# A change to a kernel

A Trainium2 kernel in raw Bass. Each change is traced through the code before it is run; then its result is given, and at the end why.

## The inputs

The reference program's inputs, by name, type and shape:

~~~text
x: float32 [1250, 768]
src: int32 [41250]
dst: int32 [41250]
L0_gnn_W: float32 [768, 768]
L0_gnn_b: float32 [768]
L1_gnn_W1: float32 [768, 1024]
L1_gnn_a_src1: float32 [4, 256]
L1_gnn_a_dst1: float32 [4, 256]
L1_gnn_b1: float32 [1024]
L1_gnn_g1: float32 [1024]
L1_gnn_be1: float32 [1024]
L1_gnn_Wr1: float32 [768, 1024]
L1_gnn_br1: float32 [1024]
L1_gnn_W2: float32 [1024, 768]
L1_gnn_a_src2: float32 [1, 768]
L1_gnn_a_dst2: float32 [1, 768]
L1_gnn_b2: float32 [768]
L1_gnn_g2: float32 [768]
L1_gnn_be2: float32 [768]
L1_gnn_Wr2: float32 [1024, 768]
L1_gnn_br2: float32 [768]
~~~

## The kernel

This version passes the check below. Parts that the changes do not touch are left out, as marked.

~~~python
from contextlib import ExitStack
import concourse.bass as bass
from concourse import mybir
P = 128
N = 1250
T = -(-N // P)
NP = T * P
LAST = N - (T - 1) * P
E = 41250
ET = -(-E // P)
D = 768
KD = D // P
H, HID = 4, 256
HC = H * HID
KH = HC // P
HS = HID + 2
XS = D + 2
WSCALE = 64.0
LN_EPS = 1e-5
SOFTMAX_EPS = 1e-16
SLOPE = 0.2
NEG_BIG = -3e38
WD = 16
NB = NP // WD
SUBS = P // WD
G = 6
GP = G // 2
KSLOTS, CSLOTS = 4, 3
ETP = -(-ET // G) * G
IOTAS = 8
TAIL = 1
PACK = 10
W_LAG = 2
def pieces_until(b):
    return max(0, min(b + 1 - W_LAG, KD)) if b < SUBS else KD + (b + 1 - SUBS) * (T - 1) * KD // (NB - SUBS)
G_SHIFT = 18
G_INVERSE = -(-2 ** G_SHIFT // G)
EG = -(-ET // P)
KS = 2 * NP
PAD_DST = 2000
RANGE_BIG = 1024.0
# ... lines 42 to 44 left out
PSLOTS = 5
ESLOTS = 3
EVICT_AT = 3
LN_AT, LN_STEP = 5, 7
TR_AFTER, LOW_AFTER = 3, 10
# ... lines 50 to 53 left out
HALVES = T // C1
E2SLOTS, F2SLOTS = 4, 2
AHEAD = 2
PAIRS = 3
R2_AFTER = {0: 3, 4: 4, 7: 5, 10: 6, 13: 7, 16: 8, 19: 9}
KB = 1024
def gnn_program(nc, x, src, dst, W0, b0, W1, a_src1, a_dst1, b1, g1, be1, Wr1, br1,
                W2, a_src2, a_dst2, b2, g2, be2, Wr2, br2, out):
    dt = mybir.dt
    f32, f16, bf16, i32, i16, u16 = dt.float32, dt.float16, dt.bfloat16, dt.int32, dt.int16, dt.uint16
    ALU, AX, ACT = mybir.AluOpType, mybir.AxisListType, mybir.ActivationFunctionType
    ds = bass.ds
    bytes_of = {f32: 4, i32: 4, f16: 2, bf16: 2, i16: 2, u16: 2}
    with ExitStack() as ctx:
        def sem(name):
            return ctx.enter_context(nc.semaphore(name))
        ARENA = 207 * KB
        arena = ctx.enter_context(nc.sbuf_tensor("arena", [P, ARENA // 4], f32))
        psum = ctx.enter_context(nc.psum_tensor("psum", [P, 8 * 512], f32))
# ... lines 73 to 88 left out
        def small(shape, dtype, parts=P):
            nonlocal pos
            v = at(pos, shape, dtype, parts)
            n = 1
            for s in shape:
                n *= s
            pos += -(-n * bytes_of[dtype] // 4) * 4
            return v
        ident = small([P], f32)
# ... lines 98 to 133 left out
        par_rows = at(4 * KB, [4, HC], f32)
        CT = at(20 * KB, [T, NP], u16)
# ... lines 136 to 145 left out
        RING = G * (T * WD + P) * 2
# ... lines 147 to 149 left out
        KEY_IO = 4 * T * WD
# ... lines 151 to 177 left out
        h_sb = at(156 * KB, [T, D], f32)
        y0 = at(186 * KB, [2, D], f32)
        x1_sb = x_sb
        neg = at(70 * KB, [T, NP], bf16)
        x1t_hi = at(95 * KB, [KD, NP], f16)
        x1t_lo = at(110 * KB, [KD, NP], f16)
        w1_hi = at(156 * KB, [KD, HC], f16)
        w1_lo = at(168 * KB, [KD, HC], f16)
        wst1 = [at(b * KB, [HC], f32) for b in (192, 196, 200)]
        xl_pairs = [at(b * KB, [2, T, HS], f32) for b in (45, 186)]
        xl = [xl_pairs[h // 2][:, h % 2] for h in range(H)]
# ... lines 189 to 230 left out
        r2_ld = [at(107 * KB, [D], f32), at(110 * KB, [D], f32)]
        def bank(i, n=512, parts=P):
            return psum[0:parts, 512 * i:512 * i + n]
        p_key, p_lo3, p_min, p_max, p_rng = bank(4, EG * P), bank(5, EG * P), bank(6, EG * P, NB), bank(7, EG * P, NB), bank(4, 2 * NB, 1)
        p_c = [bank(4 + i, T * WD) for i in range(CSLOTS)]
        p_deg, p_flag = bank(7, 2 * T), psum[0:1, 512 * 7 + 32:512 * 7 + 33]
        p_neg = [psum[:, 512 * i:512 * i + NP // 2].bitcast(f16) for i in (4, 2)]
        p_out = [psum[:, 1024 * i:1024 * i + D] for i in range(2)]
        p_tr = [psum[:, 3072:3072 + D], psum[:, 0:D]]
        p_rows = bank(1, P, 80)
        p_x = [psum[:, 1024 + 1024 * i:2048 + 1024 * i] for i in range(2)]
        p_att = psum[:, 0:512 * C1].rearrange("p (j n) -> p j n", j=C1)
        p_h = psum[:, 512 * 6:512 * 8]
# ... lines 244 to 246 left out
        x1_d = nc.dram_tensor("x1_scratch", [T, P, D], f32).ap()
        r1_d = nc.dram_tensor("r1_scratch", [T, P, HC], f32).ap()
        r2_d = nc.dram_tensor("r2_scratch", [T, P, D], f32).ap()
        neg_d = nc.dram_tensor("neg_scratch", [P, T * NP], bf16).ap()
        as_d = nc.dram_tensor("as_scratch", [8 * NP], f32).ap()
        uv_d = nc.dram_tensor("uv_scratch", [8 * NP], f32).ap()
        def everywhere(row):
            return row.rearrange("(a n) -> a n", a=1).to_broadcast([P, row.shape[0]])
        S = {n: sem(n) for n in """
# ... lines 256 to 274 left out
            def steps_done(new=0):
                nonlocal here
                here += new
                return here + before
            def enter_loop(i, steps):
                nonlocal before
                outside = (here, before)
                before = before + i * steps
                return outside
            def leave_loop(outside, rounds, steps):
                nonlocal here, before
                assert here - outside[0] == steps, (here - outside[0], steps)
                here, before = outside[0] + rounds * steps, outside[1]
            return steps_done, enter_loop, leave_loop
        X1_ORDER = [s for i in range(T) for s in [("tr", t) for t in (2 * i, 2 * i + 1) if t < T] + [("xl", i)]]
        W_ROWS = [(W0, KD), (W1, KD), (Wr1, KD), (W2, KH), (Wr2, KH)]
        W_FIRST = [sum(k for _, k in W_ROWS[:i]) for i in range(5)]
        W_STAGE = [wst0, wst1, wstr1, wst2, wstr2]
        W_PARTS = [[[hi[:, k, :] for k in range(kn)], [lo[:, k, :] for k in range(kn)]]
                   for hi, lo, kn in ((w0_hi, w0_lo, KD), (w1_hi, w1_lo, KD), (wr1_hi, wr1_lo, KD))] + [
                       [[w2[k][:, m, :] for k in range(KH)] for m in range(2)], [wr2_hi, wr2_lo]]
        @block.sync
        def _(sp):
# ... lines 298 to 304 left out
            def weights(i, ks=None):
                for k in ks if ks is not None else range(W_ROWS[i][1]):
                    q = W_FIRST[i] + k
                    slots = len(W_STAGE[i])
                    before = q - (slots if k >= slots else 6)
                    if before >= 0:
                        sp.wait_ge(S["w_hi"], before + 1)
                        sp.wait_ge(S["w_lo"], before + 1)
                    sp.dma_start(W_STAGE[i][k % slots], W_ROWS[i][0][k * P:(k + 1) * P, :]).then_inc(S[f"w_in{q % 6}"], 16)
            for t in range(T):
# ... lines 315 to 318 left out
                else:
                    sp.wait_ge(S["pads"], 3)
                    sp.dma_start(x_sb[0:LAST, t, :], x[t * P:N, :]).then_inc(S[f"x_in{t}"], 16)
            sp.wait_ge(S["h_done"], T)
            weights(1)
            for t in range(T):
                sp.wait_ge(S["x1_ok"], t + 1)
                sp.dma_start(x1_d[t], x1_sb[:, t, :]).then_inc(S["x1_out"], 16)
            sp.wait_ge(S["neg_ok"], T)
            sp.dma_start(neg_d, neg.rearrange("p t n -> p (t n)")).then_inc(S["neg_out"], 16)
            sp.wait_ge(S["x1_out"], 16 * T)
            sp.wait_ge(S["x1_tr"], T)
            weights(2)
            def rows(c, h):
                sp.wait_ge(S["uv_free"], c * H + h + 1)
                for part in range(2):
                    sp.dma_start(uv_row[h % 2][part],
                                 everywhere(uv_d[(part * H + h) * NP + c * W1C:(part * H + h) * NP + (c + 1) * W1C])).then_inc(S[f"uvr{h % 2}"], 16)
# ... lines 337 to 348 left out
            def residual(t):
                if t >= 2:
                    sp.wait_ge(S["h1_ok"], t - 1)
                sp.dma_start(r_ld[t % 2], r1_d[t]).then_inc(S[f"r_in{t % 2}"], 16)
# ... lines 353 to 429 left out
            def param(name, row, slot, n=HC):
                pool.dma_start(par_rows[:, slot, 0:n], everywhere(row)).then_inc(S[name], 16)
# ... lines 432 to 490 left out
            def root(n, js):
                pool.wait_ge(S["ln2_var"], n + 1)
                pool.wait_ge(S["ln2_rstd"], n + 1)
                pool.tensor_tensor(rstd2[:, js], veps2[:, js], half[:, js], ALU.pow).then_inc(S["ln2_rstd"], 1)
# ... lines 495 to 501 left out
        def _(pe):
# ... lines 503 to 513 left out
            def transposes(t):
                pe.wait_ge(S[f"x_in{t}"], 16)
                if t >= 2:
                    pe.wait_ge(S["h_read"], t - 1)
                else:
                    pe.wait_ge(S["ident_ok"], 4)
                for k in range(KD):
                    last = pe.transpose(p_out[t % 2][:, k * P:(k + 1) * P], x_sb[:, t, k * P:(k + 1) * P], ident)
                last.then_inc(S["x_tr"], 1)
# ... lines 523 to 528 left out
            def product(o, lhs, rhs, t, kn, width, ks=None, begun=False):
                for k in ks or range(kn):
                    for n, part in enumerate(lhs):
                        for m, w in enumerate(rhs[:2 - n]):
                            for a in range(0, width, 512):
                                b = min(a + 512, width)
                                ins = pe.matmul(o[:, a:b], part[:, k, ds(t * P, P)], w[:, k, a:b],
                                                start=(not begun and k == 0 and n == 0 and m == 0), stop=(k == kn - 1 and n == 1))
                return ins
            def project_nodes(t, k):
                if t == 0:
                    pe.wait_ge(S["w_lo"], k + 1)
                if k == 0:
                    pe.wait_ge(S["xt_lo_ok"], t + 1)
                last = product(p_out[t % 2], (xt_hi, xt_lo), (w0_hi, w0_lo), t, KD, D, [k])
                if k == KD - 1:
                    last.then_inc(S["h_done"], 1)
            rounds = pe.alloc_register("pe_rounds")
            counts = [pe.alloc_register(f"pe_groups{i}") for i in range(KSLOTS)]
            def count_block(b):
                slot, o = b % KSLOTS, p_c[b % CSLOTS]
                pe.reg_load(rounds, n_groups[0:1, b:b + 1])
                end = pe.snap(rounds, min_val=1, max_val=ETP // G)
                if b >= CSLOTS:
                    pe.wait_ge(S["blk_free"], b - CSLOTS + 1)
                pe.matmul(o, zero_h[:, 0:P], zero_h, start=True, stop=False)
                with pe.Fori(0, end):
                    pe.wait_ge(S[f"keys_ready{slot}"], counts[slot])
                    for i in range(G):
                        last = pe.matmul(o, ring_lo[slot][:, i // 2, :, i % 2], ring_key[slot][:, i // 2, :, i % 2],
                                         start=False, stop=False)
                    last.then_inc(S[f"keys_free{slot}"], 1)
                    pe.reg_add(counts[slot], counts[slot], 1)
                t, row = b // SUBS, b % SUBS * WD
                pe.matmul(o[:, t * WD:(t + 1) * WD], ident_w[0:WD, P - WD - row:2 * P - WD - row], ident_h[0:WD, 0:WD],
                          start=False, stop=True).then_inc(S["blk_done"], 1)
            def degrees(t):
                for n, made in ((0, "blk_free"), (1, "clo_ok")):
                    pe.wait_ge(S[made], t + 1 if n else (t + 1) * SUBS)
                    for k in range(T):
                        c = c_lo[:, t, k, :] if n else c_hi[:, k, t * P:(t + 1) * P]
                        last = pe.matmul(p_deg[:, n * T + t:n * T + t + 1], c, ones_h[:, 0:1], start=(k == 0), stop=(k == T - 1))
                last.then_inc(S["deg_done"], 1)
            pe.wait_ge(S["ranges_i"], 1)
            pe.wait_ge(S["iotas"], IOTAS)
            for i in range(KSLOTS):
                pe.sem_inc(S[f"keys_free{i}"], 1)
                pe.reg_mov(counts[i], 2)
            for b in range(NB):
                count_block(b)
                t, j = b // SUBS, b % SUBS
                if j == 0 and 1 <= t < T - 1:
                    transposes(t + 1)
                for q in range(pieces_until(b - 1) if b else 0, pieces_until(b)):
                    project_nodes(q // KD, q % KD)
                if j == SUBS - 1 and 1 <= t <= T - TAIL:
                    degrees(t - 1)
            for t in range(T - TAIL, T):
                degrees(t)
            pe.wait_ge(S["over_ok"], 1)
            pe.matmul(p_flag, over, ones_f, start=True, stop=True).then_inc(S["flag_done"], 1)
            pe.wait_ge(S["flag_ok"], 1)
            big = pe.alloc_register("big_counts")
            pe.reg_load(big, flag_i[0:1, 0:1])
            pe.sem_inc(S["gcn_read"], 2)
            with pe.Fori(0, T // 2) as i:
                for par in range(2):
                    t = i * 2 + par
                    pe.wait_ge(S["gcn_read"], t + 1)
                    def aggregate(counts, k, low=False):
                        for n, part in enumerate((hs_hi, hs_lo)):
                            for a, b in ((0, 512), (512, D)):
                                ins = pe.matmul(p_out[par][:, a:b], counts, part[:, k, a:b],
                                                start=(not low and k == 0 and n == 0),
                                                stop=(not low and k == T - 1 and n == 1))
                        return ins
                    for k in range(T - 1):
                        pe.wait_ge(S["hs_lo_ok"], k + 1)
                        aggregate(c_hi[:, k, ds(t * P, P)], k)
                    pe.wait_ge(S["hs_lo_ok"], T)
                    with pe.If_ne(big, 0):
                        for k in range(T):
                            aggregate(c_lo[:, ds(t, 1), k, :].rearrange("p a n -> p (a n)"), k, True)
                    aggregate(c_hi[:, T - 1, ds(t * P, P)], T - 1).then_inc(S["gcn_done"], 1)
            def masks():
                pe.wait_ge(S["gcn_read"], T + 2)
                for t in range(T):
                    if t >= 2:
                        pe.wait_ge(S["neg_ok"], t - 1)
                    for k in range(T):
                        last = pe.transpose(p_neg[t % 2][:, k * P:(k + 1) * P], c_hi[:, k, t * P:(t + 1) * P], ident_h)
                    last.then_inc(S["neg_tr"], 1)
                pe.wait_ge(S["neg_ok"], T)
            pe.wait_ge(S["gcn_read"], T + 1)
            pe.sem_inc(S["x1t_lo_ok"], 2)
            pe.sem_inc(S["xl_read"], 2)
            for what, t in X1_ORDER:
                if what == "tr":
                    pe.wait_ge(S["x1_ok"], t + 1)
                    pe.wait_ge(S["x1t_lo_ok"], t + 1)
                    for k in range(KD):
                        last = pe.transpose(p_tr[t % 2][:, k * P:(k + 1) * P], x1_sb[:, t, k * P:(k + 1) * P], ident)
                    last.then_inc(S["x1_tr"], 1)
                    if t == 1:
                        masks()
                else:
                    pe.wait_ge(S["w_lo"], W_FIRST[2])
                    pe.wait_ge(S["x1t_lo_ok"], t + 3)
                    pe.wait_ge(S["xl_read"], t + 1)
                    product(p_x[t % 2], (x1t_hi, x1t_lo), (w1_hi, w1_lo), t, KD, HC).then_inc(S["xl_done"], 1)
            pe.wait_ge(S["w_lo"], W_FIRST[3])
            pe.wait_ge(S["br1_ok"], 8)
            for t in range(T):
                o = p_x[t % 2]
                if t < 2:
                    pe.wait_ge(S["xl_read"], T + 1 + t)
                else:
                    pe.wait_ge(S["r1_read"], t - 1)
                if t == T - 1:
                    pe.wait_ge(S["uv_ok"], 1)
                    pe.transpose(p_rows, uv.rearrange("p a t -> p (a t)"), ident).then_inc(S["uv_tr"], 1)
                for a in (0, 512):
                    pe.matmul(o[:, a:a + 512], ones_row, br1_parts[:, a:a + 512], start=True, stop=False)
                product(o, (x1t_hi, x1t_lo), (wr1_hi, wr1_lo), t, KD, HC, range(KD // 2), True)
                if t == 0:
                    pe.wait_ge(S["as_ok"], 1)
                    pe.transpose(p_rows, asd.rearrange("p a t -> p (a t)"), ident).then_inc(S["as_tr"], 1)
                product(o, (x1t_hi, x1t_lo), (wr1_hi, wr1_lo), t, KD, HC, range(KD // 2, KD), True).then_inc(S["r1_done"], 1)
            pe.wait_ge(S["uv_rows"], 1)
            pe.wait_ge(S["xl_ones"], 2)
            def product2(o, t, rhs, ks=range(KH)):
                for k in ks:
                    for n, part in enumerate((h1t_hi[t], h1t_lo[t])):
                        for m, w in enumerate(rhs[:2 - n]):
                            for a, b in ((0, 512), (512, D)):
                                ins = pe.matmul(o[:, a:b], part[:, k, :], w[k][:, a:b],
                                                start=(k == 0 and n == 0 and m == 0), stop=(k == KH - 1 and n == 1))
                return ins
            def xl2_tile(t):
                pe.wait_ge(S["h1t_lo_ok"], t + 1)
                if t >= 2:
                    pe.wait_ge(S["xl2_lo_ok"], t - 1)
                product2(p_x[t % 2], t, W_PARTS[3]).then_inc(S["xl2_done"], 1)
            def h1_transposes(t):
                pe.wait_ge(S["h1_ok"], t + 1)
                if t:
                    pe.wait_ge(S["h1t_lo_ok"], t)
                for k in range(KH):
                    last = pe.transpose(p_h[:, k * P:(k + 1) * P], att[t][:, k * P:(k + 1) * P], ident)
                last.then_inc(S["h1_tr"], 1)
            def attend1(n):
                ch, k = n // T, n % T
                pe.wait_ge(S["pf_ok"], n + 1)
                for j in range(C1):
                    if k == 0 and ch:
                        pe.wait_ge(S["att_read"], (ch - 1) * C1 + j + 1)
                    elif k == 0 and j in (2, 4):
                        pe.wait_ge(S["r1_read"], T - 2 + j // 2)
                    last = pe.matmul(p_att[:, j, 0:HID + 1], pf[n % PSLOTS][:, j * P:(j + 1) * P],
                                     xl[ch % H][:, k, 0:HID + 1], start=(k == 0), stop=(k == T - 1))
                last.then_inc(S["p_free"], 1)
# ... lines 690 to 701 left out
            def rows_of(column, tiles, o):
                for i, t in enumerate(tiles):
                    last = pe.matmul(o[:, i * P:(i + 1) * P], column[:, t:t + 1].to_broadcast([P, P]), ident, start=True, stop=True)
                return last
            pe.wait_ge(S["w_lo"], W_FIRST[4] + KH)
            for t in range(T):
# ... lines 708 to 716 left out
                elif t in (3, 4):
# ... lines 718 to 721 left out
                    for part in range(2):
                        last = rows_of(uv[:, part, :], range(half * C1, (half + 1) * C1), p_row2[part])
                    last.then_inc(S["uv2_rows"], 1)
                product2(p_x[t % 2], t, W_PARTS[4], range(KH // 2, KH)).then_inc(S["r2_done"], 1)
            pe.wait_ge(S["xl2_ones"], 1)
            pe.wait_ge(S["uvr2"], 2 * HALVES)
            for t in range(T):
# ... lines 729 to 733 left out
                for part in (((512, D), (0, 512)) if t == T - 1 else (None,)):
                    for k in range(T):
# ... lines 736 to 738 left out
                        for m, (p, xl2, ones) in enumerate(((pp_hi, xl2_hi, 1), (pp_hi, xl2_lo, 0), (pp_lo, xl2_hi, 1))):
                            for a, b in ((part,) if part else ((0, 512), (512, D))):
                                b += ones if b == D else 0
                                last = pe.matmul(p_att2[c % 2][:, j, a:b], p[n][:, t % C1 * P:(t % C1 + 1) * P], xl2[:, k, a:b],
                                                 start=(k == 0 and m == 0), stop=(k == T - 1 and m == 2))
                    last.then_inc(S["att2_done"], 1)
        @block.scalar
        def _(act):
            def cast(out_, in_, signal, scale=1.0):
                act.activation(out_, in_, ACT.Copy, scale=scale).then_inc(signal, 1)
            def weights(i, ks=None):
                for k in ks if ks is not None else range(W_ROWS[i][1]):
                    q = W_FIRST[i] + k
                    act.wait_ge(S[f"w_in{q % 6}"], 16 * (q // 6 + 1))
                    cast(W_PARTS[i][0][k], W_STAGE[i][k % len(W_STAGE[i])], S["w_hi"], WSCALE)
            def xt_high(t):
                act.wait_ge(S["x_tr"], t + 1)
                cast(xt_hi[:, :, t * P:(t + 1) * P], p_out[t % 2].rearrange("p (k n) -> p k n", k=KD), S["xt_hi_ok"])
            xt_high(0)
            xt_high(1)
            weights(0)
            for b in range(NB):
                t, j = b // SUBS, b % SUBS
                act.wait_ge(S["blk_done"], b + 1)
                for m, signal in ((CT, "ct_ok"), (c_hi, "blk_free")):
                    cast(m[:, :, b * WD:(b + 1) * WD], p_c[b % CSLOTS].rearrange("p (k j) -> p k j", k=T), S[signal])
                if j == 0 and 1 <= t < T - 1:
                    xt_high(t + 1)
                if j == SUBS - 1:
                    act.wait_ge(S["h_done"], t + 1)
                    cast(h_sb[:, t, :], p_out[t % 2], S["h_read"], 1 / WSCALE)
            act.wait_ge(S["h_read"], T)
            act.wait_ge(S["dinv_ok"], 2)
            for t in range(T):
                act.activation(hs_hi[:, t, :], h_sb[:, t, :], ACT.Copy, scale=dinv[:, t:t + 1]).then_inc(S["hs_hi_ok"], 1)
            act.wait_ge(S["hs_lo_ok"], T)
            weights(1)
            for what, t in X1_ORDER:
                if what == "tr":
                    act.wait_ge(S["x1_tr"], t + 1)
                    cast(x1t_hi[:, :, t * P:(t + 1) * P], p_tr[t % 2].rearrange("p (k n) -> p k n", k=KD), S["x1t_hi_ok"])
                else:
                    weights(2, WR1_AT.get(t, ()))
            act.sem_inc(S["uv_free"], 2)
            def r1_evict(t):
                act.wait_ge(S["r1_done"], t + 1)
                if t >= 2:
                    act.wait_ge(S[f"r1_out{t % 2}"], 16 * (t // 2))
                cast(r_st[t % 2], p_x[t % 2], S["r1_read"], 1 / WSCALE)
            act.wait_ge(S["xl_done"], T)
            for t in range(T - 1):
                r1_evict(t)
            def xl2_high(t):
                act.wait_ge(S["xl2_done"], t + 1)
                cast(xl2_hi[:, t, 0:D], p_x[t % 2][:, 0:D], S["xl2_hi_ok"], 1 / WSCALE)
            def h1_high(t):
                act.wait_ge(S["h1_tr"], t + 1)
                cast(h1t_hi[t], p_h.rearrange("p (k n) -> p k n", k=KH), S["h1t_hi_ok"])
            def evict(ch):
                act.wait_ge(S["rsum_ok"], ch + 1)
                for j in range(C1):
                    act.activation(att[ch // H * C1 + j][:, ch % H * HID:(ch % H + 1) * HID], p_att[:, j, 0:HID], ACT.Copy,
                                   scale=rsum[:, j:j + 1]).then_inc(S["att_read"], 1)
            def exps(n):
                ch, k, s = n // T, n % T, n % ESLOTS
                if k == EVICT_AT and ch:
                    evict(ch - 1)
                if k == 0:
                    act.wait_ge(S[f"uvr{ch % 2}"], (ch // 2 + 1) * 32)
                if n >= ESLOTS:
                    act.wait_ge(S["pf_ok"], n - ESLOTS + 1)
                for e, row, a in ((e1, uv_row[ch % 2][0], asd), (e2, uv_row[ch % 2][1], as_s)):
                    act.activation(e[s], row, ACT.Exp, bias=a[:, ch % H, k:k + 1]).then_inc(S["ex_ok"], 1)
# ... lines 812 to 839 left out
            def shift_rows(half):
                act.wait_ge(S["uv2_rows"], half + 1)
                for part, row in enumerate((u2_row, v2_row)):
                    cast(row[:, half * W2C:(half + 1) * W2C], p_row2[part], S["uvr2"])
            def exps2(n):
                half, k = n // T, n % T
                if k == 0:
                    act.wait_ge(S["uvr2"], 2 * (half + 1))
                if n >= E2SLOTS:
                    act.wait_ge(S["pl2_ok"], n - E2SLOTS + 1)
                if n >= F2SLOTS:
                    act.wait_ge(S["g2_ok"], n - F2SLOTS + 1)
                for e, row, a in ((ee1[n % E2SLOTS], u2_row, asd), (ee2[n % F2SLOTS], v2_row, as_s)):
                    act.activation(e, row[:, half * W2C:(half + 1) * W2C], ACT.Exp, bias=a[:, 0, k:k + 1]).then_inc(S["ex2_ok"], 1)
            def high2(n):
                if n == T:
                    act.wait_ge(S["r2_done"], C1)
                elif n == T + 8:
                    act.wait_ge(S["r2_done"], T)
                act.wait_ge(S["pf2_ok"], n + 1)
                cast(pp_hi[n], ee1[n % E2SLOTS], S["ph2_ok"])
# ... lines 861 to 870 left out
        def _(dve):
            steps_done, enter_loop, leave_loop = step_count()
            def weights(i, ks=None):
                for k in ks if ks is not None else range(W_ROWS[i][1]):
                    q = W_FIRST[i] + k
                    dve.wait_ge(S[f"w_in{q % 6}"], 16 * (q // 6 + 1))
                    dve.wait_ge(S["w_hi"], q + 1)
                    dve.scalar_tensor_tensor(W_PARTS[i][1][k], W_STAGE[i][k % len(W_STAGE[i])], WSCALE, W_PARTS[i][0][k],
                                             ALU.mult, ALU.subtract).then_inc(S["w_lo"], 1)
# ... lines 880 to 943 left out
            def xt_low(t):
                dve.wait_ge(S["xt_hi_ok"], t + 1)
                cols = slice(t * P, (t + 1) * P)
                dve.tensor_tensor(xt_lo[:, :, cols], p_out[t % 2].rearrange("p (k n) -> p k n", k=KD), xt_hi[:, :, cols],
                                  ALU.subtract).then_inc(S["xt_lo_ok"], 1)
            dve.wait_ge(S["dve"], steps_done())
            dve.wait_ge(S["ranges_i"], 1)
# ... lines 951 to 955 left out
            def one_hots(b):
# ... lines 957 to 961 left out
                with dve.Fori(first, end, G) as tile:
                    g = nc.s_assert_within(tile, 0, 2 * ETP - G, skip_runtime_bounds_check_because="the loop ends at 2 ETP at most, in steps of G from its start")
                    def pairs(v, width):
                        return v[:, ds(g, G)].rearrange("p (a c) -> p a c", c=2).unsqueeze(2).to_broadcast([P, GP, width, 2])
                    dve.wait_ge(S[f"keys_free{slot}"], counts[slot])
                    dve.tensor_tensor(ring_lo[slot], lo_io.unsqueeze(1).to_broadcast([P, GP, P, 2]), pairs(lo_s, P), ALU.is_equal)
                    dve.tensor_tensor(ring_key[slot], key_io[b % SUBS].unsqueeze(1).to_broadcast([P, GP, T * WD, 2]),
                                      pairs(keys, T * WD), ALU.is_equal).then_inc(S[f"keys_ready{slot}"], 1)
                    dve.reg_add(counts[slot], counts[slot], 1)
            def low_counts(t):
                dve.wait_ge(S["blk_free"], (t + 1) * SUBS)
                cols = slice(t * P, (t + 1) * P)
                dve.tensor_tensor(c_lo[:, t], CT[:, :, cols], c_hi[:, :, cols], ALU.subtract).then_inc(S["clo_ok"], 1)
            for b in range(NB):
                t, j = b // SUBS, b % SUBS
# ... lines 977 to 980 left out
                    xt_low(b)
                elif b < W_LAG + KD:
                    weights(0, [b - W_LAG])
                if j == SUBS // 2 and t + 1 < T:
                    dve.wait_ge(S["blk_done"], t * SUBS)
                    dve.tensor_scalar(key_s[(t + 1) % 2], key_s[t % 2], float(-P), None, ALU.add).then_inc(S["key_shift"], 1)
                if j == SUBS // 2 + 1 and 1 <= t < T - 1:
                    xt_low(t + 1)
                if j == SUBS // 2 + 2 and 1 <= t <= T - TAIL:
                    low_counts(t - 1)
            for t in range(T - TAIL, T):
                low_counts(t)
            dve.wait_ge(S["deg_done"], T)
            dve.tensor_copy(deg_hi, p_deg[:, 0:T]).then_inc(S["dve"], 1)
# ... lines 995 to 998 left out
            dve.wait_ge(S["dve"], steps_done(1))
            dve.tensor_reduce(over, zz[:, 0, :], axis=AX.X, op=ALU.max).then_inc(S["over_ok"], 1)
            dve.wait_ge(S["flag_done"], 1)
            dve.tensor_copy(flag_i[0:1], p_flag).then_inc(S["flag_ok"], 1)
            dve.wait_ge(S["dinv_ok"], 2)
            for t in range(T):
                dve.wait_ge(S["hs_hi_ok"], t + 1)
                dve.scalar_tensor_tensor(hs_lo[:, t, :], h_sb[:, t, :], dinv[:, t:t + 1], hs_hi[:, t, :],
                                         ALU.mult, ALU.subtract).then_inc(S["hs_lo_ok"], 1)
            def moments(y, width, signal):
                for m in range(2):
                    ins = dve.bn_stats(stats[:, m, :], y[:, m * width // 2:(m + 1) * width // 2])
                ins.then_inc(S["dve"], 1)
                dve.wait_ge(S["dve"], steps_done(1))
                dve.bn_aggr(mv, stats.rearrange("p a b -> p (a b)")).then_inc(S["dve"], 1)
                dve.wait_ge(S["dve"], steps_done(1))
                dve.tensor_scalar(veps, mv[:, 1:2], LN_EPS, None, ALU.add).then_inc(signal, 1)
            dve.wait_ge(S["par_b0"], 16)
            for t in range(T):
                xt, y = x_sb[:, t, :], y0[:, t % 2, :]
                dve.wait_ge(S["gcn_done"], t + 1)
                dve.scalar_tensor_tensor(y, p_out[t % 2], dinv[:, t:t + 1], xt, ALU.mult, ALU.add).then_inc(S["gcn_read"], 1)
                dve.wait_ge(S["gcn_read"], t + 3)
                dve.tensor_tensor(y, y, par_rows[:, 2, 0:D], ALU.add).then_inc(S["dve"], 1)
                dve.wait_ge(S["dve"], steps_done(1))
                moments(y, D, S["gcn_var"])
                dve.wait_ge(S["gcn_rstd"], t + 2)
                dve.tensor_scalar(xt, y, mv[:, 0:1], rstd, ALU.subtract, ALU.mult).then_inc(S["x1_ok"], 1)
                dve.wait_ge(S["x1_ok"], t + 1)
                if 2 <= t < 2 + KD:
                    weights(1, [t - 2])
            def masks():
                for t in range(T):
                    dve.wait_ge(S["neg_tr"], t + 1)
                    dve.tensor_scalar(neg[:, t, :], p_neg[t % 2], 0.0, NEG_BIG, ALU.is_equal, ALU.mult).then_inc(S["neg_ok"], 1)
            def max_as(row, col, t, out_, mask):
                dve.wait_ge(S["dve"], steps_done() - 1)
                dve.tensor_tensor_reduce(out=out_, in0=mask, in1=row, scale=1.0, scalar=NEG_BIG,
                                         op0=ALU.add, op1=ALU.max, accum_out=mx[:, col, t:t + 1]).then_inc(S["dve"], 1)
                steps_done(1)
            def project(t, heads, width, psum_, junk_, rows=(0, 1)):
                if t:
                    dve.wait_ge(S["dve"], steps_done())
                for j in range(2 * heads):
                    a = slice(j % heads * width, (j % heads + 1) * width)
                    ins = dve.tensor_tensor_reduce(out=junk_[:, j, :], in0=psum_[:, a], in1=par_rows[:, rows[j // heads], a], scale=1.0,
                                                   scalar=0.0, op0=ALU.mult, op1=ALU.add, accum_out=asd_w[:, j, t:t + 1])
                ins.then_inc(S["dve"], 1)
                steps_done(1)
            dve.wait_ge(S["par_a1s"], 16)
            dve.wait_ge(S["par_a1d"], 16)
            for what, t in X1_ORDER:
                if what == "tr":
                    dve.wait_ge(S["x1t_hi_ok"], t + 1)
                    dve.tensor_tensor(x1t_lo[:, :, t * P:(t + 1) * P], p_tr[t % 2].rearrange("p (k n) -> p k n", k=KD),
                                      x1t_hi[:, :, t * P:(t + 1) * P], ALU.subtract).then_inc(S["x1t_lo_ok"], 1)
                    if t == 1:
                        masks()
                else:
                    dve.wait_ge(S["xl_done"], t + 1)
                    project(t, H, HID, p_x[t % 2], a_junk)
                    if t == 0:
                        dve.wait_ge(S["par_b1"], 16)
                    for i, pair in enumerate(xl_pairs):
                        cols = slice(2 * i * HID, 2 * (i + 1) * HID)
                        ins = dve.scalar_tensor_tensor(pair[:, :, t, 0:HID], p_x[t % 2][:, cols].rearrange("p (h n) -> p h n", h=2), 1 / WSCALE,
                                                       par_rows[:, 2, cols].rearrange("p (h n) -> p h n", h=2), ALU.mult, ALU.add)
                    ins.then_inc(S["xl_read"], 1)
                    weights(2, WR1_AT.get(t, ()))
            dve.wait_ge(S["dve"], steps_done())
            dve.tensor_scalar(asd, asd_w, 1 / WSCALE, None, ALU.mult).then_inc(S["as_ok"], 1)
            dve.wait_ge(S["as_ok"], 1)
            dve.tensor_scalar(as_s, asd[:, 0:H, :], SLOPE, None, ALU.mult).then_inc(S["dve"], 1)
            dve.wait_ge(S["dve"], steps_done(1))
            dve.wait_ge(S["as_tr"], 1)
            dve.tensor_copy(rows_sb, p_rows).then_inc(S["as_rows"], 1)
            dve.wait_ge(S["xl_done"], T)
            for t in range(T):
                second = t // (T // 2)
# ... lines 1078 to 1086 left out
            def shifts(heads, signal):
                ad, z, m = asd[:, heads:2 * heads, :], zz[:, 0:heads, :], mm[:, 0:heads, :]
                dve.tensor_tensor(z, mx[:, 0:heads, :], ad, ALU.add).then_inc(S["dve"], 1)
                dve.wait_ge(S["dve"], steps_done(1))
                dve.scalar_tensor_tensor(m, z, SLOPE, z, ALU.mult, ALU.max).then_inc(S["dve"], 1)
                dve.wait_ge(S["dve"], steps_done(1))
                dve.tensor_tensor(uv[:, 0:heads, :], ad, m, ALU.subtract).then_inc(S["dve"], 1)
                dve.wait_ge(S["dve"], steps_done(1))
                dve.scalar_tensor_tensor(uv[:, heads:2 * heads, :], ad, SLOPE, m, ALU.mult, ALU.subtract).then_inc(signal, 1)
            shifts(H, S["uv_ok"])
            dve.wait_ge(S["uv_tr"], 1)
            dve.wait_ge(S["as_dram"], 16)
            dve.tensor_copy(rows_sb, p_rows).then_inc(S["uv_rows"], 1)
            def xl2_low(t):
                dve.wait_ge(S["xl2_hi_ok"], t + 1)
                if t == 0:
                    dve.wait_ge(S["par_a2s"], 16)
                    dve.wait_ge(S["par_a2d"], 16)
                project(t, 1, D, p_x[t % 2], a2_junk, rows=(3, 2))
                dve.scalar_tensor_tensor(xl2_lo[:, t, 0:D], p_x[t % 2][:, 0:D], 1 / WSCALE, xl2_hi[:, t, 0:D],
                                         ALU.mult, ALU.subtract).then_inc(S["xl2_lo_ok"], 1)
            def sums(ch):
                dve.wait_ge(S["p_free"], (ch + 1) * T)
                dve.tensor_scalar(ssum, p_att[:, :, HID:HID + 1].rearrange("p j n -> p (j n)"), SOFTMAX_EPS, None, ALU.add).then_inc(S["dve"], 1)
                dve.wait_ge(S["dve"], steps_done(1))
                if ch:
                    dve.wait_ge(S["att_read"], ch * C1)
                dve.reciprocal(rsum, ssum).then_inc(S["rsum_ok"], 1)
# ... lines 1115 to 1128 left out
            def norm_start(t):
                y = att[t]
                dve.wait_ge(S["att_read"], (t // C1 * H + H - 1) * C1 + t % C1 + 1)
                moments(y, HC, S["ln_var"])
                dve.scalar_tensor_tensor(y, y, mv[:, 0:1], par_rows[:, 1, :], ALU.subtract, ALU.mult).then_inc(S["dve"], 1)
                steps_done(1)
            def norm_end(t):
                y = att[t]
                dve.wait_ge(S["ln_rstd"], t + 2)
                dve.wait_ge(S["dve"], steps_done())
                dve.scalar_tensor_tensor(y, y, rstd, par_rows[:, 0, :], ALU.mult, ALU.add).then_inc(S["dve"], 1)
                dve.wait_ge(S["dve"], steps_done(1))
                dve.wait_ge(S[f"r_in{t % 2}"], (t // 2 + 1) * 16)
                dve.scalar_tensor_tensor(y, y, 0.0, r_ld[t % 2], ALU.max, ALU.add).then_inc(S["h1_ok"], 1)
            def h1_low(t):
                dve.wait_ge(S["h1t_hi_ok"], t + 1)
                dve.tensor_tensor(h1t_lo[t], p_h.rearrange("p (k n) -> p k n", k=KH), h1t_hi[t], ALU.subtract).then_inc(S["h1t_lo_ok"], 1)
# ... lines 1146 to 1179 left out
            def max2(first, end):
                for i in range(first, end):
                    dve.wait_ge(S[f"neg_in{i}"], 16)
                    max_as(as2_row, 0, i, junk2[i % 2], neg2[i])
            def xb_sum(t):
                dve.wait_ge(S[f"xb_in{t % 2}"], 16 * (t // 2 + 1))
                dve.tensor_tensor(xb_ld[t % 2], xb_ld[t % 2], par_rows[:, 3, 0:D], ALU.add).then_inc(S["dve"], 1)
                dve.wait_ge(S["dve"], steps_done(1))
            def r2_evict(t):
                dve.wait_ge(S["r2_done"], t + 1)
                if t >= 2:
                    dve.wait_ge(S[f"r2_out{t % 2}"], 16 * (t // 2))
                dve.scalar_tensor_tensor(r2_st[t % 2], p_x[t % 2][:, 0:D], 1 / WSCALE, xb_ld[t % 2],
                                         ALU.mult, ALU.add).then_inc(S["r2_sb"], 1)
# ... lines 1194 to 1209 left out
            def low2(n):
                dve.wait_ge(S["ph2_ok"], n + 1)
                dve.tensor_tensor(pp_lo[n], ee1[n % E2SLOTS], pp_hi[n], ALU.subtract).then_inc(S["pl2_ok"], 1)
# ... lines 1213 to 1228 left out
            LAST_CUTS = (0, 512, D)
            def spread(j, part, ends):
                for m in part:
                    ins = dve.bn_stats(stats2[:, j, m * 6:(m + 1) * 6], y2[j][:, ends[m]:ends[m + 1]])
                return ins
            def moments2(js, pieces):
                for j in js:
                    ins = dve.bn_aggr(mv2[:, j, :], stats2[:, j, 0:6 * pieces])
                ins.then_inc(S["dve"], 1)
                dve.wait_ge(S["dve"], steps_done(1))
                dve.tensor_scalar(veps2[:, js[0]:js[-1] + 1], mv2[:, js[0]:js[-1] + 1, 1:2].rearrange("p j a -> p (j a)"), LN_EPS, None,
                                  ALU.add).then_inc(S["ln2_var"], 1)
            HALF_CUTS = (0, D // 2, D)
# ... lines 1242 to 1297 left out
_INS = ["x", "src", "dst", "L0_gnn_W", "L0_gnn_b", "L1_gnn_W1", "L1_gnn_a_src1", "L1_gnn_a_dst1", "L1_gnn_b1",
        "L1_gnn_g1", "L1_gnn_be1", "L1_gnn_Wr1", "L1_gnn_br1", "L1_gnn_W2", "L1_gnn_a_src2", "L1_gnn_a_dst2",
        "L1_gnn_b2", "L1_gnn_g2", "L1_gnn_be2", "L1_gnn_Wr2", "L1_gnn_br2"]
def kernel(**inputs):
# ... lines 1302 to 1307 left out
    for name in _INS:
        a = _np.ascontiguousarray(inputs[name])
        arrays[f"in_{name}_dram"] = a
        args.append(nc.dram_tensor(f"in_{name}_dram", a.shape, _mybir.dt.from_np(a.dtype), kind="ExternalInput").ap())
    out = nc.dram_tensor("out_dram", (N, D), _mybir.dt.float32, kind="ExternalOutput").ap()
# ... lines 1313 to 1316 left out
~~~

## The check

Each version is built for the chip and then run in the instruction-level simulator with its race detector on. The run must end, and the outputs must be finite and agree with the reference within bounds. A version can fail by a data race, a semaphore race, a deadlock, NaN or inf, wrong values, a read of memory that it has not written, or a refusal by the build. The simulator fills memory that was never written with NaN and refuses most reads of bytes that still belong to an earlier tile. The race detector takes semaphore waits and drains, with what follows from them, as order. Queue order serves between TensorE's matmuls and transposes, except in the row-tile case below; on another engine it does not order a compute instruction's write after an earlier compute instruction's read, whatever the distance. It also counts as data races, when nothing orders them, two engines on one PSUM bank and 32-partition quadrant, reads included; two matmuls from different row tiles of one tiling mode into one bank and quadrant; and two Pool instructions in which different Q7 cores both read or both write the same 16 partitions, the cores being counted from each operand's start partition. A wait on an engine's compute instruction covers its earlier compute instructions. Most reads of SBUF or PSUM bytes last written under another tensor's name are refused, padding included.

## Change 1, to the kernel above

~~~diff
--- before.py
+++ after.py
@@ -31,8 +31,10 @@
 TAIL = 1
 PACK = 10
 W_LAG = 2
+HELD = 5
+HS_FIRST = 3
 def pieces_until(b):
-    return max(0, min(b + 1 - W_LAG, KD)) if b < SUBS else KD + (b + 1 - SUBS) * (T - 1) * KD // (NB - SUBS)
+    return max(0, min(b + 1 - W_LAG, KD)) if b < SUBS else KD + (b + 1 - SUBS) * ((T - 1) * KD - HELD) // (NB - SUBS)
 G_SHIFT = 18
 G_INVERSE = -(-2 ** G_SHIFT // G)
 EG = -(-ET // P)
@@ -234,7 +236,7 @@
         p_key, p_lo3, p_min, p_max, p_rng = bank(4, EG * P), bank(5, EG * P), bank(6, EG * P, NB), bank(7, EG * P, NB), bank(4, 2 * NB, 1)
         p_c = [bank(4 + i, T * WD) for i in range(CSLOTS)]
         p_deg, p_flag = bank(7, 2 * T), psum[0:1, 512 * 7 + 32:512 * 7 + 33]
-        p_neg = [psum[:, 512 * i:512 * i + NP // 2].bitcast(f16) for i in (4, 2)]
+        p_neg = [psum[:, 512 * i:512 * i + NP // 2].bitcast(f16) for i in (6, 0)]
         p_out = [psum[:, 1024 * i:1024 * i + D] for i in range(2)]
         p_tr = [psum[:, 3072:3072 + D], psum[:, 0:D]]
         p_rows = bank(1, P, 80)
@@ -286,7 +288,10 @@
                 assert here - outside[0] == steps, (here - outside[0], steps)
                 here, before = outside[0] + rounds * steps, outside[1]
             return steps_done, enter_loop, leave_loop
-        X1_ORDER = [s for i in range(T) for s in [("tr", t) for t in (2 * i, 2 * i + 1) if t < T] + [("xl", i)]]
+        X1_ORDER = [("tr", 0), ("tr", 1)]
+        X1_ORDER += [s for k in range(KD) for s in [("part", 0, k)] + ([("neg", k - 3)] if k >= 3 else [])] + [("xl", 0)]
+        X1_ORDER += [s for k in range(KD) for s in [("part", 1, k)] + [[("neg", 3)], [("tr", 2)], [("neg", 4), ("tr", 3)], [("neg", 5), ("neg", 6)], [("neg", 7)], [("neg", 8), ("neg", 9)]][k]] + [("xl", 1)]
+        X1_ORDER += [s for i in range(2, T) for s in [("tr", t) for t in (2 * i, 2 * i + 1) if t < T] + [("xl", i)]]
         W_ROWS = [(W0, KD), (W1, KD), (Wr1, KD), (W2, KH), (Wr2, KH)]
         W_FIRST = [sum(k for _, k in W_ROWS[:i]) for i in range(5)]
         W_STAGE = [wst0, wst1, wstr1, wst2, wstr2]
@@ -585,6 +590,8 @@
                     degrees(t - 1)
             for t in range(T - TAIL, T):
                 degrees(t)
+            for q in range(T * KD - HELD, T * KD):
+                project_nodes(q // KD, q % KD)
             pe.wait_ge(S["over_ok"], 1)
             pe.matmul(p_flag, over, ones_f, start=True, stop=True).then_inc(S["flag_done"], 1)
             pe.wait_ge(S["flag_ok"], 1)
@@ -610,29 +617,40 @@
                         for k in range(T):
                             aggregate(c_lo[:, ds(t, 1), k, :].rearrange("p a n -> p (a n)"), k, True)
                     aggregate(c_hi[:, T - 1, ds(t * P, P)], T - 1).then_inc(S["gcn_done"], 1)
-            def masks():
-                pe.wait_ge(S["gcn_read"], T + 2)
-                for t in range(T):
-                    if t >= 2:
-                        pe.wait_ge(S["neg_ok"], t - 1)
+            pe.wait_ge(S["gcn_read"], T + 1)
+            pe.sem_inc(S["x1t_lo_ok"], 2)
+            pe.sem_inc(S["xl_read"], 2)
+            def slot_read(t, last):
+                if last and last[0] == "neg":
+                    pe.wait_ge(S["neg_ok"], last[1] + 1)
+                elif last:
+                    pe.wait_ge(S["x1t_lo_ok"], last[1] + 3)
+            used = [None, None]
+            for what, t, *k in X1_ORDER:
+                if what == "tr":
+                    pe.wait_ge(S["x1_ok"], t + 1)
+                    slot_read(t, used[t % 2])
+                    for k in range(KD):
+                        last = pe.transpose(p_tr[t % 2][:, k * P:(k + 1) * P], x1_sb[:, t, k * P:(k + 1) * P], ident)
+                    last.then_inc(S["x1_tr"], 1)
+                    used[t % 2] = (what, t)
+                elif what == "neg":
+                    slot_read(t, used[t % 2])
                     for k in range(T):
                         last = pe.transpose(p_neg[t % 2][:, k * P:(k + 1) * P], c_hi[:, k, t * P:(t + 1) * P], ident_h)
                     last.then_inc(S["neg_tr"], 1)
-                pe.wait_ge(S["neg_ok"], T)
-            pe.wait_ge(S["gcn_read"], T + 1)
-            pe.sem_inc(S["x1t_lo_ok"], 2)
-            pe.sem_inc(S["xl_read"], 2)
-            for what, t in X1_ORDER:
-                if what == "tr":
-                    pe.wait_ge(S["x1_ok"], t + 1)
-                    pe.wait_ge(S["x1t_lo_ok"], t + 1)
-                    for k in range(KD):
-                        last = pe.transpose(p_tr[t % 2][:, k * P:(k + 1) * P], x1_sb[:, t, k * P:(k + 1) * P], ident)
-                    last.then_inc(S["x1_tr"], 1)
-                    if t == 1:
-                        masks()
-                else:
-                    pe.wait_ge(S["w_lo"], W_FIRST[2])
+                    used[t % 2] = (what, t)
+                elif what == "part":
+                    if k[0] == 0:
+                        if t == 0:
+                            pe.wait_ge(S["gcn_read"], T + 2)
+                            pe.wait_ge(S["w_lo"], W_FIRST[2])
+                        pe.wait_ge(S["x1t_lo_ok"], t + 3)
+                        pe.wait_ge(S["xl_read"], t + 1)
+                    last = product(p_x[t % 2], (x1t_hi, x1t_lo), (w1_hi, w1_lo), t, KD, HC, k)
+                    if k[0] == KD - 1:
+                        last.then_inc(S["xl_done"], 1)
+                elif t >= 2:
                     pe.wait_ge(S["x1t_lo_ok"], t + 3)
                     pe.wait_ge(S["xl_read"], t + 1)
                     product(p_x[t % 2], (x1t_hi, x1t_lo), (w1_hi, w1_lo), t, KD, HC).then_inc(S["xl_done"], 1)
@@ -754,6 +772,9 @@
             def xt_high(t):
                 act.wait_ge(S["x_tr"], t + 1)
                 cast(xt_hi[:, :, t * P:(t + 1) * P], p_out[t % 2].rearrange("p (k n) -> p k n", k=KD), S["xt_hi_ok"])
+            def node_evict(t):
+                act.wait_ge(S["h_done"], t + 1)
+                cast(h_sb[:, t, :], p_out[t % 2], S["h_read"], 1 / WSCALE)
             xt_high(0)
             xt_high(1)
             weights(0)
@@ -764,20 +785,21 @@
                     cast(m[:, :, b * WD:(b + 1) * WD], p_c[b % CSLOTS].rearrange("p (k j) -> p k j", k=T), S[signal])
                 if j == 0 and 1 <= t < T - 1:
                     xt_high(t + 1)
-                if j == SUBS - 1:
-                    act.wait_ge(S["h_done"], t + 1)
-                    cast(h_sb[:, t, :], p_out[t % 2], S["h_read"], 1 / WSCALE)
-            act.wait_ge(S["h_read"], T)
+                if j == SUBS - 1 and t < T - 1:
+                    node_evict(t)
             act.wait_ge(S["dinv_ok"], 2)
             for t in range(T):
+                if t == HS_FIRST:
+                    node_evict(T - 1)
+                    act.wait_ge(S["h_read"], T)
                 act.activation(hs_hi[:, t, :], h_sb[:, t, :], ACT.Copy, scale=dinv[:, t:t + 1]).then_inc(S["hs_hi_ok"], 1)
             act.wait_ge(S["hs_lo_ok"], T)
             weights(1)
-            for what, t in X1_ORDER:
+            for what, t, *_ in X1_ORDER:
                 if what == "tr":
                     act.wait_ge(S["x1_tr"], t + 1)
                     cast(x1t_hi[:, :, t * P:(t + 1) * P], p_tr[t % 2].rearrange("p (k n) -> p k n", k=KD), S["x1t_hi_ok"])
-                else:
+                elif what == "xl":
                     weights(2, WR1_AT.get(t, ()))
             act.sem_inc(S["uv_free"], 2)
             def r1_evict(t):
@@ -1013,6 +1035,10 @@
                 dve.bn_aggr(mv, stats.rearrange("p a b -> p (a b)")).then_inc(S["dve"], 1)
                 dve.wait_ge(S["dve"], steps_done(1))
                 dve.tensor_scalar(veps, mv[:, 1:2], LN_EPS, None, ALU.add).then_inc(signal, 1)
+            def x1t_low(t):
+                dve.wait_ge(S["x1t_hi_ok"], t + 1)
+                dve.tensor_tensor(x1t_lo[:, :, t * P:(t + 1) * P], p_tr[t % 2].rearrange("p (k n) -> p k n", k=KD),
+                                  x1t_hi[:, :, t * P:(t + 1) * P], ALU.subtract).then_inc(S["x1t_lo_ok"], 1)
             dve.wait_ge(S["par_b0"], 16)
             for t in range(T):
                 xt, y = x_sb[:, t, :], y0[:, t % 2, :]
@@ -1020,6 +1046,8 @@
                 dve.scalar_tensor_tensor(y, p_out[t % 2], dinv[:, t:t + 1], xt, ALU.mult, ALU.add).then_inc(S["gcn_read"], 1)
                 dve.wait_ge(S["gcn_read"], t + 3)
                 dve.tensor_tensor(y, y, par_rows[:, 2, 0:D], ALU.add).then_inc(S["dve"], 1)
+                if t == T - 1:
+                    x1t_low(0)
                 dve.wait_ge(S["dve"], steps_done(1))
                 moments(y, D, S["gcn_var"])
                 dve.wait_ge(S["gcn_rstd"], t + 2)
@@ -1027,10 +1055,9 @@
                 dve.wait_ge(S["x1_ok"], t + 1)
                 if 2 <= t < 2 + KD:
                     weights(1, [t - 2])
-            def masks():
-                for t in range(T):
-                    dve.wait_ge(S["neg_tr"], t + 1)
-                    dve.tensor_scalar(neg[:, t, :], p_neg[t % 2], 0.0, NEG_BIG, ALU.is_equal, ALU.mult).then_inc(S["neg_ok"], 1)
+            def mask(t):
+                dve.wait_ge(S["neg_tr"], t + 1)
+                dve.tensor_scalar(neg[:, t, :], p_neg[t % 2], 0.0, NEG_BIG, ALU.is_equal, ALU.mult).then_inc(S["neg_ok"], 1)
             def max_as(row, col, t, out_, mask):
                 dve.wait_ge(S["dve"], steps_done() - 1)
                 dve.tensor_tensor_reduce(out=out_, in0=mask, in1=row, scale=1.0, scalar=NEG_BIG,
@@ -1047,23 +1074,25 @@
                 steps_done(1)
             dve.wait_ge(S["par_a1s"], 16)
             dve.wait_ge(S["par_a1d"], 16)
-            for what, t in X1_ORDER:
-                if what == "tr":
-                    dve.wait_ge(S["x1t_hi_ok"], t + 1)
-                    dve.tensor_tensor(x1t_lo[:, :, t * P:(t + 1) * P], p_tr[t % 2].rearrange("p (k n) -> p k n", k=KD),
-                                      x1t_hi[:, :, t * P:(t + 1) * P], ALU.subtract).then_inc(S["x1t_lo_ok"], 1)
+            def xl_evict(t):
+                for i, pair in enumerate(xl_pairs):
+                    cols = slice(2 * i * HID, 2 * (i + 1) * HID)
+                    ins = dve.scalar_tensor_tensor(pair[:, :, t, 0:HID], p_x[t % 2][:, cols].rearrange("p (h n) -> p h n", h=2), 1 / WSCALE,
+                                                   par_rows[:, 2, cols].rearrange("p (h n) -> p h n", h=2), ALU.mult, ALU.add)
+                ins.then_inc(S["xl_read"], 1)
+            for what, t, *_ in X1_ORDER:
+                if what == "tr" and t:
+                    x1t_low(t)
+                elif what == "neg":
+                    mask(t)
+                elif what == "xl":
                     if t == 1:
-                        masks()
-                else:
+                        dve.wait_ge(S["par_b1"], 16)
+                        xl_evict(0)
                     dve.wait_ge(S["xl_done"], t + 1)
                     project(t, H, HID, p_x[t % 2], a_junk)
-                    if t == 0:
-                        dve.wait_ge(S["par_b1"], 16)
-                    for i, pair in enumerate(xl_pairs):
-                        cols = slice(2 * i * HID, 2 * (i + 1) * HID)
-                        ins = dve.scalar_tensor_tensor(pair[:, :, t, 0:HID], p_x[t % 2][:, cols].rearrange("p (h n) -> p h n", h=2), 1 / WSCALE,
-                                                       par_rows[:, 2, cols].rearrange("p (h n) -> p h n", h=2), ALU.mult, ALU.add)
-                    ins.then_inc(S["xl_read"], 1)
+                    if t:
+                        xl_evict(t)
                     weights(2, WR1_AT.get(t, ()))
             dve.wait_ge(S["dve"], steps_done())
             dve.tensor_scalar(asd, asd_w, 1 / WSCALE, None, ALU.mult).then_inc(S["as_ok"], 1)
~~~

### Trace

1. Hunks, with T = 10, KD = 6, NB = 80, SUBS = 8, NP = 1280.
- `HELD = 5`, `HS_FIRST = 3`; `pieces_until` now ends at 6 + 49 = 55 pieces instead of 60.
- `p_neg` moves from banks 4–5 and 2–3 to columns 3072–3711 (banks 6–7) and 0–639 (banks 0–1), the banks of `p_tr[0]` and `p_tr[1]`.
- `X1_ORDER` gains "part" and "neg" entries.
- PE: pieces 55–59 (tile 9, k = 1..5, `p_out[1]`, banks 2–3) follow the last `degrees`.
- PE: `masks` is dissolved; `slot_read` and `used` guard the shared banks; tiles 0 and 1 of the W1 product go by parts.
- ACT: `node_evict(9)` and the wait `h_read >= T` move into the `hs_hi` loop at t = 3.
- DVE: `x1t_low(0)` moves into the last GCN trip; `mask(t)` is called per tile; `xl_evict(0)` is delayed to ("xl", 1).

2. Piece schedule. For b ≥ 8 the count is 6 + (b − 7)·49 // 72. `h_done` reaches t + 1 after piece 6(t + 1) − 1. ACT waits for it at b = 8t + 7, before it evicts block 8t + 8; as far as `blk_free` goes, PE can still run up to block 8t + 10, since `count_block(b)` needs `blk_free >= b − 2`.
- t = 1: 12 pieces are needed. b = 15 gives 6 + 392 // 72 = 11; b = 16 gives 6 + 441 // 72 = 12.
- At b = 16 (t = 2, j = 0) PE runs `count_block(16)`, then `transposes(3)`, then the pieces.
- `transposes(3)` holds `pe.wait_ge(S["h_read"], t - 1)`, that is `h_read >= 2`.

3. Can `h_read` reach 2 at that point? Its only printed increment is in `node_evict`: `cast(h_sb[:, t, :], p_out[t % 2], S["h_read"], ...)` after `act.wait_ge(S["h_done"], t + 1)`. ACT calls `node_evict(0)` at b = 7 and `node_evict(1)` at b = 15, so the value 2 needs `h_done >= 2`. In `project_nodes`, `h_done` is incremented only `if k == KD - 1`. For tile 1 that is piece q = 11.

4. Where is piece 11 issued? The loop is `range(pieces_until(b - 1), pieces_until(b))`.
- b = 7 is below SUBS: min(6, 6) = 6, so pieces 0–5 are out and `h_done` becomes 1.
- b = 8: 6 + 49 // 72 = 6, no piece.
- b = 9: 98 // 72 = 1, total 7, q = 6.
- b = 10: 147 // 72 = 2, total 8, q = 7.
- b = 11: 196 // 72 = 2, total 8.
- b = 12: 245 // 72 = 3, total 9, q = 8.
- b = 13: 294 // 72 = 4, total 10, q = 9.
- b = 14: 343 // 72 = 4, total 10.
- b = 15: 392 // 72 = 5, total 11, q = 10.
- b = 16: 441 // 72 = 6, total 12, q = 11.

Piece 11 stands at b = 16, after `if j == 0 and 1 <= t < T - 1: transposes(t + 1)` in the PE stream. In the passing code the factor is 54: b = 15 gives 6 + 432 // 72 = 12, six pieces per eight blocks, so tile t completes at b = 8t + 7, ahead of the transposes. The new factor of 49 spreads the delay over tiles 1 to 9 instead of holding back only the last five pieces.

5. Operator order of the new formula: `(b + 1 - SUBS) * ((T - 1) * KD - HELD) // (NB - SUBS)` evaluates left to right as (8 · 49) // 72 = 5 at b = 15. At b = 79 it gives 72 · 49 // 72 = 49, total 55, which matches the start `T * KD - HELD` = 55 of the added loop. The counts of step 4 hold.

6. The cycle. PE at b = 16 stops on `h_read >= 2`, placed before the six transposes of tile 3 and before the matmuls of piece 11. ACT at b = 15 stops on `h_done >= 2`, which only the last matmul of piece 11 raises. Does another increment break it? Lines 523 to 528, which would hold the calls for `transposes(0)` and `transposes(1)`, and the `finish`, `kernel`, `make_weights` and `one_hots` parts are left out. The printed waits agree with a start value of 0 for both semaphores: ACT's old wait `h_read >= T` matches ten casts, and SP's `h_done >= T` matches ten tiles. The wait in `transposes(3)` also has a purpose: the transposes overwrite `p_out[1]`, which holds tile 1's unfinished sum. Each engine waits for an instruction that lies behind the other's wait, on every schedule.

7. Does anything fail before b = 16? `transposes(2)` at b = 8 waits for `h_read >= 1`, given by `node_evict(0)` at b = 7 after piece 5, and writes `p_out[0]`. Piece 6 (tile 1, k = 0) moves from b = 9 (108 // 72 = 1) to b = 9 again and waits for `xt_lo_ok >= 2` before it writes `p_out[1]`. `count_block(16)` needs `blk_free >= 14`, which ACT supplies by b = 13. Blocks up to 16 use banks 4–6 as before, so the early part differs only by later issue of pieces 7–10 on PE. DVE's `xt_low(2)` at b = 13 waits for `xt_hi_ok >= 3`, from ACT at b = 8. No new unordered access lies ahead of the stop.

8. Later place, `hs_hi` for t = 0..2 on ACT. These read `h_sb[:, t]`, written by ACT's own casts, and the wait `h_read >= T` now comes only at t = 3. Is the write ordered before the read? `transposes(t + 2)` on PE waited for `h_read >= t + 1`; later `degrees` raise `deg_done`, which DVE waits for. The link from there to `dinv_ok` is left out, so this place stays open, and it lies after the stop.

9. Later place, shared banks 6–7 and 0–1. The order is tr0, tr1, parts of tile 0 with neg0–2, xl0, then parts of tile 1 with neg3, tr2, neg4, tr3, neg5–9. neg0 follows tr0 and waits for `x1t_lo_ok >= 3`; neg2 waits for `neg_ok >= 1`; tr2 follows neg2 and waits for `neg_ok >= 3`; neg4 waits for `x1t_lo_ok >= 5`. DVE walks the same list, so these are met. tr0 has `used[0] = None` and writes banks 6–7 after `x1_ok >= 1`, which follows DVE's read of `p_flag` in bank 7. tr1 writes banks 0–1 after `gcn_read >= 11`, which covers the read of `p_out[0]` for t = 8.

10. Later place, the removed waits. `gcn_read >= T + 2` returns at ("part", 0, 0), before `p_x[0]` (banks 2–3, the old `p_out[1]`) is written. The closing `neg_ok >= T` is gone, and its job for banks 2–5 ends with the move of `p_neg`; tr4 and tr5 wait for `neg_ok >= 9` and `>= 10`. `xl_evict(0)` runs at ("xl", 1), after mask 9, so the reads of `c_hi` by the neg transposes precede the write to `xl_pairs`. The products of tile 2 wait for `xl_read >= 3`, two from `sem_inc` and one from `xl_evict(0)`. `product(..., k)` receives the list `[k]`, with `start` at k = 0 only. These places close.

11. Operands and space: no allocation grows, and the `p_neg` views remain 640 fp32 columns seen as f16, so no new ground for a refusal by the build appears.

12. Weighing. The cycle of step 6, PE on `h_read >= 2` at b = 16 against ACT on `h_done >= 2` at b = 15, is certain on every schedule and comes early in the counting phase. The open question of step 8 is only possible and lies beyond it. The forecast is a deadlock.

Verdict before the run: it deadlocks (chance of passing: 2 in 100).

### Result

The version deadlocked.

~~~text
DeadlockException: Deadlock detected!
simulate(): machine quiescent with 41 timeline(s) still parked — deadlock:
  core 0 I-1013: parked on SemWait { wait: SyncWait { sync_type: semaphore, id: 136, ant_name: Some("h_read"), wait_mode: sem_ge_imm, wait_value: Some(2), wait_reg: None }, receive_overhead_ns: 29 }
  core 0 I-11906: parked on SemWait { wait: SyncWait { sync_type: semaphore, id: 116, ant_name: Some("keys_free1"), wait_mode: sem_ge_reg, wait_value: None, wait_reg: Some("DVE_dve_groups1") }, receive_overhead_ns: 11 }
  core 0 I-372: parked on SemWait { wait: SyncWait { sync_type: semaphore, id: 119, ant_name: Some("blk_done"), wait_mode: sem_ge_imm, wait_value: Some(80), wait_reg: None }, receive_overhead_ns: 8 }
  core 0 I-6659: parked on SemWait { wait: SyncWait { sync_type: semaphore, id: 135, ant_name: Some("h_done"), wait_mode: sem_ge_imm, wait_value: Some(2), wait_reg: None }, receive_overhead_ns: 8 }
~~~

## Trying a fix

Step 6 found this cycle: I-1013 is PE in `transposes(3)` on `h_read` 2, and I-6659 is ACT on `h_done` 2. The cut message prints four of 41 timelines. `pieces_until` must keep the old rate and cap the total at 55.

~~~diff
--- before.py
+++ after.py
@@ -35,5 +35,5 @@
 HS_FIRST = 3
 def pieces_until(b):
-    return max(0, min(b + 1 - W_LAG, KD)) if b < SUBS else KD + (b + 1 - SUBS) * ((T - 1) * KD - HELD) // (NB - SUBS)
+    return max(0, min(b + 1 - W_LAG, KD)) if b < SUBS else KD + min((b + 1 - SUBS) * (T - 1) * KD // (NB - SUBS), (T - 1) * KD - HELD)
 G_SHIFT = 18
 G_INVERSE = -(-2 ** G_SHIFT // G)
~~~

At b = 15 the count is again 12, and each tile up to 8 ends at b = 8t + 7. From b = 73 the cap holds it at 55, so the added loop issues exactly pieces 55 to 59. The risk is the early `hs_hi` and `hs_lo` writes for tiles 0 to 2, which may share unprinted addresses with operands of the held pieces. The order of the reordered x1 stage closes on the printed lines. Chance of passing: 82 in 100.

The patched version passed the check.

The run confirms that the old rate with a cap at 55 removes the cycle; the race detector accepts the held loop and early `hs_hi` writes. No chip run was made. It keeps all waits and held pieces, but gives up the even thinning to 49. The block loops' evictions and transposes could follow the slower rate instead.

"closes on the printed lines" is false: `project(0)` on DVE now writes `a_junk` at ("xl", 0), before the transposes of neg3 to neg9 read `c_hi`, and the addresses of both are left out.

## Why change 1 failed

The rule comes from the code: a wait cannot be met by an increment that stands behind it in a cycle of engine streams. Both waits stand in the passing kernel, where 432 // 72 = 6 finished tile 1 at b = 15, ahead of `transposes(3)` in the PE stream.

A chip would hang too (not run): the Trainium skill, "Debugging Trainium Hangs", lists unsatisfiable semaphore waits as a cause of hangs.

The trace in hindsight. Step 4 decided it by placing piece 11 at b = 16, behind `transposes(3)`; step 6 closed the cycle.

Step 7 is false in "later issue of pieces 7–10": with factor 54, piece 7 stood at b = 10 (162 // 72 = 2) and piece 9 at b = 13 (324 // 72 = 4), as in change 1; of those four only 8 and 10 move.

Step 6 guessed what left-out lines hold; step 10 orders the `c_hi` reads before the write to `xl_pairs`, but its "These places close" is too strong: it missed the earlier write to `a_junk`, which the left-out addresses keep open. The lines doubted in step 8 remain in the patched version, so the checker accepts them there.

To carry over. When a formula that spreads pieces of work over loop trips changes its rate, recompute the trip in which each tile's signalling piece is issued. Compare it with every wait still tied to a fixed trip on the same engine and on the engine that answers it.
